# Re-ordering of vector and scalar work around the phase boundaries of the two attention layers, and direct production of the rounded exponentials in the second layer

A Trainium2 kernel in raw Bass, reviewed for correctness before it was run.

## The reference

~~~python
import numpy as np
import jax
import jax.numpy as jnp
def _softmax(x, axis=-1):
    return jax.nn.softmax(x, axis=axis)
def _gelu(x):
    return jax.nn.gelu(x, approximate=True)
def _silu(x):
    return jax.nn.silu(x)
def _sigmoid(x):
    return jax.nn.sigmoid(x)
def _layernorm(x, axis=-1, eps=1e-05):
    m = jnp.mean(x, axis=axis, keepdims=True)
    v = jnp.var(x, axis=axis, keepdims=True)
    return (x - m) / jnp.sqrt(v + eps)
def _scatter_add(tgt, idx, src, axis=0):
    return tgt.at[idx].add(src)
def _segment_sum(src, seg, n):
    return jax.ops.segment_sum(src, seg, n)
kernel_name = 'mk_adj_preln_d2_adj_r2_e0e623'
def setup_inputs(seed: int=0):
    np.random.seed(seed)
    _w = jnp.asarray
    def _rec_inputs():
        import jax
        import jax.numpy as jnp
        _gk = jax.random.key(seed)
        x = -0.0005963 + 1.001 * jax.random.normal(jax.random.fold_in(_gk, 1), (3327, 256), jnp.float32)
        _w = (1.0 + jnp.arange(3327, dtype=jnp.float32)) ** (-0.5)
        _w = _w / _w.mean()
        _pij = jnp.clip(0.00240457 * _w[:, None] * _w[None, :], 0.0, 1.0)
        _a = jax.random.uniform(jax.random.fold_in(_gk, 2), (3327, 3327)) < _pij
        _af = _a.astype(jnp.float32)
        adj = _af
        return (x, adj)
    x, adj = _rec_inputs()
    def _L0_gnn_setup():
        import jax, jax.numpy as jnp
        import numpy as np
        N = 3072
        D_IN = 256
        D_OUT = 256
        DENSITY = 0.005
        key = jax.random.key(seed)
        ks = jax.random.split(key, 12)
        x = jax.random.normal(ks[0], (N, D_IN), dtype=jnp.float32)
        adj_a = (jax.random.uniform(ks[1], (N, N)) < DENSITY).astype(jnp.float32)
        adj_b = (jax.random.uniform(ks[2], (N, N)) < DENSITY).astype(jnp.float32)
        W_sa = jax.random.normal(ks[3], (D_IN, D_OUT), dtype=jnp.float32) * (1.414 / np.sqrt(D_IN + D_OUT))
        a_sa = jax.random.normal(ks[4], (1, 2 * D_OUT), dtype=jnp.float32) * (1.414 / np.sqrt(1 + 2 * D_OUT))
        stdv = 1.0 / np.sqrt(D_OUT)
        W_gcnb = jax.random.uniform(ks[5], (D_IN, D_OUT), minval=-stdv, maxval=stdv, dtype=jnp.float32)
        b_gcnb = jax.random.uniform(ks[6], (D_OUT,), minval=-stdv, maxval=stdv, dtype=jnp.float32)
        s = 1.0 / np.sqrt(2 * D_IN)
        Wa = jax.random.uniform(ks[7], (1, 2 * D_IN), minval=-s, maxval=s, dtype=jnp.float32)
        ba = jax.random.uniform(ks[8], (1,), minval=-s, maxval=s, dtype=jnp.float32)
        Wb = jax.random.uniform(ks[9], (1, 2 * D_IN), minval=-s, maxval=s, dtype=jnp.float32)
        bb = jax.random.uniform(ks[10], (1,), minval=-s, maxval=s, dtype=jnp.float32)
        return {'x': x, 'adj_a': adj_a, 'adj_b': adj_b, 'W_sa': W_sa, 'a_sa': a_sa, 'W_gcnb': W_gcnb, 'b_gcnb': b_gcnb, 'Wa': Wa, 'ba': ba, 'Wb': Wb, 'bb': bb}
    _L0_gnn_all = _L0_gnn_setup()
    _L0_gnn_in = {k: v for k, v in _L0_gnn_all.items() if k in ('W_sa', 'a_sa', 'W_gcnb', 'b_gcnb', 'Wa', 'ba', 'Wb', 'bb')}
    del _L0_gnn_all
    def _L1_gnn_setup():
        import jax, jax.numpy as jnp
        import numpy as np
        N = 4096
        D_IN = 256
        D_OUT = 256
        NEG_BIG = -9000000000000000.0
        key = jax.random.key(seed)
        kx, ka, kw, kb, kn, ke = jax.random.split(key, 6)
        x = jax.random.normal(kx, (N, D_IN), dtype=jnp.float32)
        adj = (jax.random.uniform(ka, (N, N)) > 0.9).astype(jnp.float32)
        stdv = 1.0 / np.sqrt(D_OUT)
        weight = jax.random.uniform(kw, (D_IN, D_OUT), minval=-stdv, maxval=stdv, dtype=jnp.float32)
        bias = jax.random.uniform(kb, (D_OUT,), minval=-stdv, maxval=stdv, dtype=jnp.float32)
        node_w = jax.random.uniform(kn, (D_IN, 1), minval=-1.0, maxval=1.0, dtype=jnp.float32)
        stdv_e = 1.0 / np.sqrt(D_IN)
        edge_w = jax.random.uniform(ke, (D_IN, D_IN), minval=-stdv_e, maxval=stdv_e, dtype=jnp.float32)
        return {'x': x, 'adj': adj, 'weight': weight, 'bias': bias, 'node_w': node_w, 'edge_w': edge_w}
    _L1_gnn_all = _L1_gnn_setup()
    _L1_gnn_in = {k: v for k, v in _L1_gnn_all.items() if k in ('weight', 'bias', 'node_w', 'edge_w')}
    del _L1_gnn_all
    return {'x': x, 'adj': adj, 'L0_gnn_W_sa': _L0_gnn_in['W_sa'], 'L0_gnn_a_sa': _L0_gnn_in['a_sa'], 'L0_gnn_W_gcnb': _L0_gnn_in['W_gcnb'], 'L0_gnn_b_gcnb': _L0_gnn_in['b_gcnb'], 'L0_gnn_Wa': _L0_gnn_in['Wa'], 'L0_gnn_ba': _L0_gnn_in['ba'], 'L0_gnn_Wb': _L0_gnn_in['Wb'], 'L0_gnn_bb': _L0_gnn_in['bb'], 'L1_gnn_weight': _L1_gnn_in['weight'], 'L1_gnn_bias': _L1_gnn_in['bias'], 'L1_gnn_node_w': _L1_gnn_in['node_w'], 'L1_gnn_edge_w': _L1_gnn_in['edge_w']}
def reference(x, adj, L0_gnn_W_sa, L0_gnn_a_sa, L0_gnn_W_gcnb, L0_gnn_b_gcnb, L0_gnn_Wa, L0_gnn_ba, L0_gnn_Wb, L0_gnn_bb, L1_gnn_weight, L1_gnn_bias, L1_gnn_node_w, L1_gnn_edge_w):
    import jax
    import jax.numpy as jnp
    def _L0_gnn_ref(x, adj_a, adj_b, W_sa, a_sa, W_gcnb, b_gcnb, Wa, ba, Wb, bb):
        import jax, jax.numpy as jnp
        import numpy as np
        N = 3072
        D_IN = 256
        D_OUT = 256
        DENSITY = 0.005
        type_sum_a = adj_a @ x
        type_sum_b = adj_b @ x
        attn_a = jax.nn.sigmoid(jnp.concatenate([type_sum_a, x], axis=1) @ Wa.T + ba)
        attn_b = jax.nn.sigmoid(jnp.concatenate([type_sum_b, x], axis=1) @ Wb.T + bb)
        h = x @ W_sa
        Hd = h.shape[1]
        s_left = h @ a_sa[0, :Hd]
        s_right = h @ a_sa[0, Hd:]
        scores = s_left[:, None] + s_right[None, :]
        e = jnp.where(adj_a != 0, jnp.exp(-jax.nn.leaky_relu(scores, 0.01)), 0.0)
        attn = e / (jnp.sum(e, axis=1, keepdims=True) + 1e-05)
        x_a = attn @ h
        x_b = adj_b @ (x @ W_gcnb) + b_gcnb
        return jax.nn.sigmoid(attn_a * x_a + attn_b * x_b)
    def _L1_gnn_ref(x, adj, weight, bias, node_w, edge_w):
        import jax, jax.numpy as jnp
        import numpy as np
        N = 4096
        D_IN = 256
        D_OUT = 256
        NEG_BIG = -9000000000000000.0
        node_att = jax.nn.softmax(x @ node_w, axis=0)
        h = x @ edge_w
        e = h @ h.T
        e = jnp.where(adj > 0, e, NEG_BIG)
        edge_att = jax.nn.softmax(e, axis=1)
        combined_att = node_att * edge_att
        support = x @ weight
        output = adj * combined_att @ support
        return output + bias
    h = jnp.maximum(_layernorm(x, axis=-1), 0.0)
    x = x + _L0_gnn_ref(h, adj, adj, L0_gnn_W_sa, L0_gnn_a_sa, L0_gnn_W_gcnb, L0_gnn_b_gcnb, L0_gnn_Wa, L0_gnn_ba, L0_gnn_Wb, L0_gnn_bb)
    h = jnp.maximum(_layernorm(x, axis=-1), 0.0)
    x = x + _L1_gnn_ref(h, adj, L1_gnn_weight, L1_gnn_bias, L1_gnn_node_w, L1_gnn_edge_w)
    return x
_drawn_inputs = setup_inputs
def setup_inputs(seed=0):
    import zlib
    import numpy as np
    out = dict(_drawn_inputs(seed))
    spreads = {}
    factors = {'L0_gnn_a_sa': 8.0,
     'L0_gnn_b_gcnb': 8.0,
     'L0_gnn_Wa': 4.339,
     'L1_gnn_weight': 8.0,
     'L1_gnn_node_w': 8.0,
     'L1_gnn_edge_w': 8.0}
    for name, (base, spread) in spreads.items():
        noise = np.random.default_rng([zlib.crc32(name.encode()), seed]).standard_normal(out[name].shape)
        drawn = base * np.exp(spread * noise) if base else spread * noise
        out[name] = jnp.asarray(drawn.astype(out[name].dtype))
    for name, factor in factors.items():
        out[name] = (out[name] * factor).astype(out[name].dtype)
    return out
~~~

## The kernel before

This version passed the check below.

Parts that the change does not touch are left out, as marked.

~~~python
from contextlib import ExitStack
import concourse.bass as bass
from concourse import mybir
from concourse.alu_op_type import AluOpType as ALU
ACT = mybir.ActivationFunctionType
F32, F16, BF16, U32, I32 = mybir.dt.float32, mybir.dt.float16, mybir.dt.bfloat16, mybir.dt.uint32, mybir.dt.int32
X, XY = mybir.AxisListType.X, mybir.AxisListType.XY
P = 128
BANK = 512
H_SCALE = 16.0
W_TOP = 64.0
OUT_SCALE = 1.0 / 16.0
UNSCALE = 1.0 / (H_SCALE * W_TOP * OUT_SCALE)
G_SCALE = 1024.0
MASKED = 1.0e30
LN_EXP_SCALE = 8.317766166719343
EPS_LN, EPS_ATT = 1e-5, 1e-5
RSQRT_BITS = 1597463007.0
SA, GC, ED, WT, ND, SM = 0, 256, 512, 768, 1024, 1025
WCOLS = 1032
GROUPS = [(SA, 256), (GC, 256), (ED, 256), (WT, 256), (ND, 1), (SM, 6)]
SPLITS = [(ND, 7), (GC, 256), (SA, 256), (ED, 512)]
G_SA, G_GC, G_ED, G_WT, G_ND, G_SM = range(6)
U_R, U_L = SM + 4, SM + 5
def build(nc, x, adj, W_sa, a_sa, W_gcnb, b_gcnb, Wa, ba, Wb, bb, weight, bias, node_w, edge_w, out):
    N, D = x.shape
    KC = D // P
    T = -(-N // P)
    NP = T * P
    TAIL = N - (T - 1) * P
    assert D == 256 and T % 2 == 0 and 0 < TAIL < P
    CHUNKS = [(c, min(BANK, NP - c)) for c in range(0, NP, BANK)]
    NCH = len(CHUNKS)
    CV = D + 2
    BPB = BANK // P
    GROUPS_T = [(g, min(2 * BPB, T - g)) for g in range(0, T, 2 * BPB)]
    NG = len(GROUPS_T)
    X_PARTS = [(0, 6), (6, 6), (12, 6), (18, T - 18)]
    W_LOADS = 11
    SUP = 4
    RB = 4
    assert NG == 4
    assert NCH == 7
    PAIRS = T // 2
    SB = 4
    assert PAIRS % 2 == 1 and PAIRS > 2 * SB
    with ExitStack() as ctx:
        def sb(name, shape, dt=F32):
            return ctx.enter_context(nc.sbuf_tensor(name, shape, dt))
        def sem(name):
            return ctx.enter_context(nc.semaphore(name))
# ... lines 52 to 119 left out
        adj_turned = nc.dram_tensor("adj_turned", [T, P, NP], F16, kind="Internal").ap()
        sl_row = nc.dram_tensor("sl_row", [1, NP], F32, kind="Internal").ap()
        tb = [ctx.enter_context(nc.psum_tensor(f"turn{k}", [P, BANK], F32)) for k in range(4)]
        acc_a = [ctx.enter_context(nc.psum_tensor(f"acc_a{b}", [P, BANK], F32)) for b in range(2)]
        acc_b = [ctx.enter_context(nc.psum_tensor(f"acc_b{b}", [P, BANK], F32)) for b in range(2)]
# ... lines 125 to 217 left out
        def _(sp):
# ... lines 219 to 240 left out
            sp.wait_ge(sl_stored, 16)
            sp.dma_start(slb[:, :], sl_row[0, :].partition_broadcast(P)).then_inc(slb_ok, 16)
            sp.wait_ge(cast_ok, 2)
            load(3, 1)
# ... lines 245 to 274 left out
        def _(pool):
            nc.gpsimd.memset(ident[:, :], 0.0).then_inc(ident_ok, 1)
            nc.gpsimd.memset(adjr[:, :, N:NP], 0.0).then_inc(adj_pad, 1)
            pool.wait_ge(ident_ok, 1)
            nc.gpsimd.affine_select(out=ident[:, :], in_=ident[:, :], compare_op=ALU.not_equal, fill=1.0,
                                    base=0, pattern=[[-1, P]], channel_multiplier=1).then_inc(ident_ok, 1)
            pool.wait_ge(ident_ok, 2)
            nc.gpsimd.tensor_copy(ident16[:, :], ident[:, :]).then_inc(ident_ok, 1)
            pool.wait_ge(w_amax, len(GROUPS))
            nc.gpsimd.partition_all_reduce(amax_all[:, :], amax[:, :], P, bass.bass_isa.ReduceOp.max).then_inc(pool_sum, 1)
            pool.wait_ge(w_pow2, 1)
            for g, (c, w) in enumerate(GROUPS):
                nc.gpsimd.tensor_scalar(wall[:, :, c:c + w], wall[:, :, c:c + w], wscale[:, g:g + 1], 1.0,
                                        ALU.mult, ALU.mult).then_inc(w_scaled, 1)
            pool.wait_ge(w_scaled, len(GROUPS))
            for n, (c, w) in enumerate(SPLITS):
                nc.gpsimd.tensor_scalar(whi[:, :, c:c + w], wall[:, :, c:c + w], 1.0, 0.0, ALU.mult, ALU.add).then_inc(w_hi, 1)
                pool.wait_ge(w_hi, n + 1)
                nc.gpsimd.tensor_tensor(wlo[:, :, c:c + w], wall[:, :, c:c + w], whi[:, :, c:c + w],
                                        ALU.subtract).then_inc(w_split, 1)
            def cast(t, b, first=False):
                pool.wait_ge(adj_ready[b], 8 * (t - b) + 16)
                if not first:
                    pool.wait_ge(turn_mm, NG * t)
                carry(pool, pool_mark)
                nc.gpsimd.tensor_scalar(adj16[:, :], adjr[:, b, :], 1.0, 0.0, ALU.mult, ALU.add).then_inc(cast_ok, 1)
            pool.wait_ge(adj_pad, 1)
            cast(0, 0, True)
            pool.wait_ge(nmx_ok, 1)
            nc.gpsimd.partition_all_reduce(nmx_all, nmx, P, bass.bass_isa.ReduceOp.max).then_inc(pool_sum, 1)
            def low(t, b, first):
                pool.wait_ge(num_hi, t + 1)
                if not first:
                    pool.wait_ge(v_done, t - 1)
                nc.gpsimd.tensor_tensor(num[:, b, 1], chain_t[:, b], num[:, b, 0], ALU.subtract).then_inc(num_lo, 1)
            cast(1, 1)
            low(0, 0, True)
            cast(2, 0)
            low(1, 1, True)
            cast(3, 1)
            with pool.Fori(2, T - 3, 2) as t0:
                for b in range(2):
                    low(t0 + b, b, False)
                    cast(t0 + b + 2, b)
            low(T - 2, 0, False)
            low(T - 1, 1, False)
            pool.wait_ge(z_ok, T)
            nc.gpsimd.affine_select(out=nodes[:, T - 1:T], in_=nodes[:, T - 1:T], compare_op=ALU.is_gt,
                                    fill=-MASKED, base=TAIL, pattern=[[0, 1]], channel_multiplier=-1).then_inc(pool_sum, 1)
            pool.wait_ge(zmax_in, 1)
            nc.gpsimd.partition_all_reduce(zmax_all, zmax, P, bass.bass_isa.ReduceOp.max).then_inc(pool_sum, 1)
            pool.wait_ge(zexp_ok, 1)
            nc.gpsimd.partition_all_reduce(zsum_all, zsum, P, bass.bass_isa.ReduceOp.add).then_inc(pool_sum, 1)
            def low(t, u, par):
                pool.wait_ge(p_hi, t + 1)
                nc.gpsimd.tensor_tensor(num[:, u, 1], scores[par][:, :, u, :], num[:, u, 0], ALU.subtract).then_inc(p_lo, 1)
            for u in range(2):
                low(u, u, 0)
            with pool.Fori(1, PAIRS - 1, 2) as p0:
                for n in range(2):
                    for u in range(2):
                        low(2 * (p0 + n) + u, u, 1 - n)
        @block.scalar
        def _(act):
# ... lines 339 to 346 left out
            act.dma_start(bg[:, :], b_gcnb.partition_broadcast(P)).then_inc(b_loaded, 16)
            act.dma_start(bw[:, :], bias.partition_broadcast(P)).then_inc(b_loaded, 16)
            act.dma_start(bab[:, 0:1], ba.partition_broadcast(P)).then_inc(b_loaded, 16)
            act.dma_start(bab[:, 1:2], bb.partition_broadcast(P)).then_inc(b_loaded, 16)
            def norm(layer, t, b, first=False):
                if not first:
                    act.wait_ge(hn_turned, T * layer + t - RB + 1)
                nc.scalar.activation(hn[layer][:, b, :], xres[:, bass.ds(t, 1), :].squeeze(), ACT.Identity,
                                     bias=shift[:, bass.ds(t, 1)], scale=rstd[:, bass.ds(t, 1)]).then_inc(hn_done, 1)
            def high(layer, t, b):
                act.wait_ge(hn_turned, T * layer + t + 1)
# ... lines 358 to 362 left out
            LOOPED = (T - RB) // RB * RB
# ... lines 364 to 371 left out
            def y_high(t, b):
                act.wait_ge(y_mm, t + 1)
                nc.scalar.activation(y_hi[:, bass.ds(t, 1), 0:D].squeeze(), y_bank[b][:, 0:D], ACT.Copy,
                                     scale=OUT_SCALE).then_inc(y_hi_ok, 1)
            with act.Fori(0, T // RB * RB - RB + 1, RB) as t0:
                for b in range(RB):
# ... lines 378 to 380 left out
            act.wait_ge(g_ok, 1)
            nc.scalar.activation(gcol[:, :], sm[:, :, 4], ACT.Exp, bias=gbias, scale=-0.01).then_inc(gcol_ok, 1)
            nc.scalar.activation(eps_col[:, :], sm[:, :, 5], ACT.Exp, bias=gbias, scale=0.01).then_inc(gcol_ok, 1)
            act.wait_ge(gcol_ok, 3)
            def v_high(t, b):
                act.wait_ge(v_mm, t + 1)
                nc.scalar.activation(v_hi[:, bass.ds(t, 1), 0:D].squeeze(), v_bank[b][:, 0:D], ACT.Copy,
                                     scale=tmp_t[:, bass.ds(t, 1)]).then_inc(v_hi_ok, 1)
            def gate_tanh(t, b):
                act.wait_ge(gate_in, t + 1)
                nc.scalar.activation(tg[:, b, :], gates[:, b, :], ACT.Tanh, scale=0.5).then_inc(gate_out, 1)
            def mix_tanh(t, b):
                act.wait_ge(mix_in, t + 1)
                nc.scalar.activation(act_out[:, b, :], mix[:, b, :], ACT.Tanh, scale=0.5).then_inc(mix_out, 1)
            def expo(t, b):
                act.wait_ge(relu_ok, t + 1)
                nc.scalar.activation(chain[:, b, :], chain[:, b, :], ACT.Exp, scale=-0.99).then_inc(exp_ok, 1)
            def turned(t, b, g, early=False):
                act.wait_ge(turn_mm, NG * t + g + 1)
                if g == 0 and not early:
# ... lines 401 to 404 left out
                nc.scalar.activation(adj_t[:, b, m:m + n].rearrange("p t i -> p (t i)"), tb16[g][:, 0:n * P],
                                     ACT.Copy).then_inc(turn_out, 1)
            def numer_high(t, b, early=False):
                act.wait_ge(mask_ok, t + 1)
                if not early:
                    act.wait_ge(v_done, t - 1)
                nc.scalar.activation(num[:, b, 0], chain_t[:, b], ACT.Copy).then_inc(num_hi, 1)
            for t in range(RB):
                v_high(t, t)
            for g in range(NG):
                turned(0, 0, g, True)
            with act.Fori(RB, T // RB * RB - RB + 1, RB) as t0:
                for b in range(RB):
                    v_high(t0 + b, b)
            for t in range(T // RB * RB, T):
                v_high(t, t % RB)
            for g in range(NG):
                turned(1, 1, g, True)
            expo(0, 0)
            numer_high(0, 0, True)
            expo(1, 1)
            numer_high(1, 1, True)
            with act.Fori(2, T - 1, 2) as t0:
                for b in range(2):
                    t = t0 + b
                    gate_tanh(t - 2, b)
                    expo(t, b)
                    turned(t, b, 0)
                    turned(t, b, 1)
# ... lines 434 to 449 left out
            def support_high(t, b):
                act.wait_ge(supp_mm, t + 1)
                nc.scalar.activation(s_hi[:, bass.ds(t, 1), 0:D].squeeze(), acc_b[b][:, 0:D], ACT.Copy,
                                     scale=OUT_SCALE).then_inc(supp_hi, 1)
            with act.Fori(RB, LOOPED - RB + 1, RB) as t0:
                for b in range(RB):
# ... lines 456 to 465 left out
            def edge_high(k, c, w, par):
                for m in range(KC):
                    act.wait_ge(edge_mm, KC * k + m + 1)
                    nc.scalar.activation(eh_t[0][:, m, bass.ds(c, w)], edge_bank[par][m][:, 0:w], ACT.Copy,
                                         scale=OUT_SCALE).then_inc(edge_hi, 1)
            with act.Fori(0, NCH - 2, 2) as k0:
                for par in range(2):
                    edge_high(k0 + par, (k0 + par) * BANK, BANK, par)
            edge_high(NCH - 1, *CHUNKS[-1], 0)
            act.wait_ge(zneg_ok, 1)
            nc.scalar.activation(nodes[:, :], nodes[:, :], ACT.Exp, bias=zmax_all, accum_out=zsum).then_inc(zexp_ok, 1)
            def make_mask(q, par):
                act.wait_ge(raw_loaded[par], 8 * (q - par) + 16)
                nc.scalar.activation(mask_all[par], raw[par], ACT.Identity, bias=lowest, scale=MASKED).then_inc(mb_ok, 1)
            def numer(t, u, par):
                act.wait_ge(sub_ok, t + 1)
                nc.scalar.activation(scores[par][:, :, u, :], scores[par][:, :, u, :], ACT.Exp, bias=lnb,
                                     scale=l1scale).then_inc(expd, 1)
            def numer_hi(t, u, par, first=False):
                act.wait_ge(expd, t + 1)
                if not first:
                    act.wait_ge(o_mm, t - 1)
                nc.scalar.activation(num[:, u, 0], scores[par][:, :, u, :], ACT.Copy).then_inc(p_hi, 1)
            def store(t):
                act.wait_ge(o_ok, t + 1)
                act.dma_start(out[bass.ds(t * P, P), :], xres[:, bass.ds(t, 1), :].squeeze()).then_inc(stored, 16)
            def pair(p, par, first=False, masks_left=True):
                numer(2 * p, 0, par)
                numer_hi(2 * p, 0, par, first)
                numer(2 * p + 1, 1, par)
                if masks_left:
                    make_mask(p + 2, par)
                if not first:
                    store(2 * p - 2)
                numer_hi(2 * p + 1, 1, par, first)
                if not first:
                    store(2 * p - 1)
            make_mask(0, 0)
            make_mask(1, 1)
            pair(0, 0, first=True)
            with act.Fori(1, PAIRS - 3, 2) as p0:
                for n in range(2):
                    pair(p0 + n, 1 - n)
            pair(PAIRS - 2, 1, masks_left=False)
# ... lines 510 to 515 left out
        def _(vec):
# ... lines 517 to 529 left out
            def x_stats(n):
                t, m = X_PARTS[n]
                vec.wait_ge(x_loaded[n], 16 if n + 1 < len(X_PARTS) else 32)
                for b in range(m):
                    v.bn_stats(stats[:, t + b, :], xres[:, t + b, :]).then_inc(st_ok, 1)
# ... lines 535 to 537 left out
            for k in range(KC):
                for q, c in ((1, U_R), (0, U_L)):
                    v.tensor_tensor_reduce(out=scrap[:, q], in0=wall[:, k, SA:SA + D], in1=arow[:, q, :], scale=1.0,
                                           scalar=0.0, op0=ALU.mult, op1=ALU.add, accum_out=wall[:, k, c:c + 1]).then_inc(u_ok, 1)
                vec.wait_ge(u_ok, 2 * (k + 1))
            for g, (c, w) in enumerate(GROUPS):
                v.tensor_reduce(amax[:, g:g + 1], wall[:, :, c:c + w], XY, ALU.max,
                                apply_absolute_value=True).then_inc(w_amax, 1)
            x_stats(2)
            x_stats(3)
            def norm_stats(a, z):
                st = stats[:, a:z, :]
                me, te, va, rs, sh = (m[:, a:z] for m in (mean, tmp_n, var, rstd, shift))
                free(v.tensor_tensor(me, st[:, :, 1], st[:, :, 4], ALU.add))
                free(v.tensor_tensor(va, st[:, :, 2], st[:, :, 5], ALU.add))
                step(v.tensor_tensor(te, st[:, :, 1], st[:, :, 4], ALU.subtract))
                free(v.tensor_scalar(va, va, 1.0 / D, EPS_LN, ALU.mult, ALU.add))
                step(v.scalar_tensor_tensor(out=te, in0=te, scalar=0.25, in1=te, op0=ALU.mult, op1=ALU.mult))
                step(v.tensor_tensor(va, va, te, ALU.add))
                step(v.tensor_scalar(rs.bitcast(I32), va.bitcast(I32), -0.5, RSQRT_BITS, ALU.mult, ALU.add))
                for scale in (1.0, 1.0, H_SCALE):
                    step(v.scalar_tensor_tensor(out=te, in0=rs, scalar=-0.5 * scale, in1=rs, op0=ALU.mult, op1=ALU.mult))
                    step(v.tensor_tensor(te, te, va, ALU.mult))
                    step(v.scalar_tensor_tensor(out=rs, in0=te, scalar=1.5 * scale, in1=rs, op0=ALU.add, op1=ALU.mult))
                step(v.scalar_tensor_tensor(out=sh, in0=me, scalar=-0.5, in1=rs, op0=ALU.mult, op1=ALU.mult))
                v.nop().then_inc(norm_ok, 1)
            def rows_low(layer, t, b):
                vec.wait_ge(rows_hi, T * layer + t + 1)
                v.scalar_tensor_tensor(out=rows_t[:, 1, :, bass.ds(t * P, P)],
                                       in0=tb[b][:, 0:D].rearrange("p (k n) -> p k n", k=KC), scalar=0.0,
                                       in1=rows_t[:, 0, :, bass.ds(t * P, P)], op0=ALU.max,
                                       op1=ALU.subtract).then_inc(rows_lo, 1)
            vec.wait_ge(st_ok, T)
            norm_stats(0, T)
            vec.wait_ge(pool_sum, 1)
            step(v.tensor_scalar(amax_all[:, :], amax_all[:, :], 1e-30, None, ALU.max))
            step(v.tensor_scalar(pow2[:, :].bitcast(U32), amax_all[:, :].bitcast(U32), 0x7F800000, None, ALU.bitwise_and))
            step(v.reciprocal(wscale[:, :], pow2[:, :]))
            step(v.tensor_scalar(wscale[:, :], wscale[:, :], W_TOP, None, ALU.mult))
            v.nop().then_inc(w_pow2, 1)
            step(v.tensor_scalar(unsc[:, :], pow2[:, :], UNSCALE, None, ALU.mult))
            step(v.tensor_tensor(l1scale, unsc[:, G_ED:G_ED + 1], unsc[:, G_ED:G_ED + 1], ALU.mult))
            step(v.tensor_scalar(fac, unsc[:, G_SM:G_SM + 1], OUT_SCALE, None, ALU.mult))
            def small_row(k, c, w):
                vec.wait_ge(small_mm, k + 1)
                v.tensor_scalar(smr[:, bass.ds(c, w)], acc_a[0][0:6, 0:w], fac[0:6], None, ALU.mult).then_inc(small_out, 1)
            for t in range(BPB):
                rows_low(0, t, t % RB)
# ... lines 586 to 596 left out
            step(v.tensor_scalar(nmx, srmin, -1.0, None, ALU.mult))
            v.nop().then_inc(nmx_ok, 1)
            def y_low(t, b):
                vec.wait_ge(y_hi_ok, t + 1)
# ... lines 601 to 608 left out
            vec.wait_ge(pool_sum, 2)
            step(v.tensor_scalar(gbias, nmx_all, -0.01, None, ALU.mult))
            v.nop().then_inc(g_ok, 1)
            step(v.tensor_copy(srt[:, :], sm[:, :, 4]))
            step(v.tensor_scalar(sm[:, :, 0:2], sm[:, :, 0:2], wscale[:, G_SM:G_SM + 1], None, ALU.mult))
            step(v.tensor_copy(y_hi[:, :, D:D + 2], sm[:, :, 0:2]))
            step(v.tensor_tensor(y_lo[:, :, D:D + 2], sm[:, :, 0:2], y_hi[:, :, D:D + 2], ALU.subtract))
            v.nop().then_inc(cols_ok, 1)
            vec.wait_ge(gcol_ok, 2)
            step(v.tensor_scalar(tmp_t[:, :], gcol[:, :], OUT_SCALE, None, ALU.mult))
            v.nop().then_inc(gcol_ok, 1)
            def v_low(t, b):
                vec.wait_ge(v_hi_ok, t + 1)
                v.scalar_tensor_tensor(out=v_lo[:, bass.ds(t, 1), 0:D].squeeze(), in0=v_bank[b][:, 0:D],
                                       scalar=tmp_t[:, bass.ds(t, 1)], in1=v_hi[:, bass.ds(t, 1), 0:D].squeeze(),
                                       op0=ALU.mult, op1=ALU.subtract).then_inc(v_lo_ok, 1)
            with vec.Fori(0, T // RB * RB - RB + 1, RB) as t0:
                for b in range(RB):
                    v_low(t0 + b, b)
            for t in range(T // RB * RB, T):
                v_low(t, t % RB)
            FIN = 9
            def finish_a(t, b):
                vec.wait_ge(v_done, t + 1)
                v.scalar_tensor_tensor(out=gates[:, b, :], in0=acc_a[b][:, D:D + 2], scalar=unsc[:, G_SM:G_SM + 1],
                                       in1=rab[:, bass.ds(t, 1), :].squeeze(), op0=ALU.mult, op1=ALU.add).then_inc(gate_in, 1)
                v.tensor_scalar(den[:, b, 0:1], acc_b[b][:, D:D + 1], eps_col[:, bass.ds(t, 1)], None,
                                ALU.add).then_inc(fin, 1)
                v.scalar_tensor_tensor(out=mix[:, b, :], in0=acc_a[b][:, 0:D], scalar=unsc[:, G_GC:G_GC + 1],
                                       in1=bg[:, :], op0=ALU.mult, op1=ALU.add).then_inc(fin, 1)
                vec.wait_ge(fin, FIN * t + 1)
                v.reciprocal(den[:, b, 1:2], den[:, b, 0:1]).then_inc(fin, 1)
            def finish_b(t, b):
                vec.wait_ge(gate_out, t + 1)
                v.tensor_scalar(tg[:, b, :], tg[:, b, :], 0.5, 0.5, ALU.mult, ALU.add).then_inc(fin, 1)
                vec.wait_ge(fin, FIN * t + 4)
                v.tensor_scalar(den[:, b, 2:3], tg[:, b, 0:1], den[:, b, 1:2], fac, ALU.mult, ALU.mult).then_inc(fin, 1)
                v.tensor_scalar(mix[:, b, :], mix[:, b, :], tg[:, b, 1:2], None, ALU.mult).then_inc(fin, 1)
                vec.wait_ge(fin, FIN * t + 6)
                v.scalar_tensor_tensor(out=mix[:, b, :], in0=acc_b[b][:, 0:D], scalar=den[:, b, 2:3],
                                       in1=mix[:, b, :], op0=ALU.mult, op1=ALU.add).then_inc(mix_in, 1)
            def finish_c(t, b):
                vec.wait_ge(mix_out, t + 1)
                v.tensor_scalar(act_out[:, b, :], act_out[:, b, :], 0.5, 0.5, ALU.mult, ALU.add).then_inc(fin, 1)
                vec.wait_ge(fin, FIN * t + 7)
                xt = xres[:, bass.ds(t, 1), :].squeeze()
                v.tensor_tensor(xt, act_out[:, b, :], xt, ALU.add).then_inc(fin, 1)
                vec.wait_ge(fin, FIN * t + 8)
                v.bn_stats(stats[:, bass.ds(t, 1), :].squeeze(), xt).then_inc(fin, 1)
            def attend(t, b, early=False):
                if not early:
                    vec.wait_ge(num_lo, t - 1)
                v.tensor_tensor(chain_t[:, b], slb[:, bass.ds(t * P, P)].unsqueeze(1).broadcast_to([P, T, P]),
                                srt[:, :].unsqueeze(2).broadcast_to([P, T, P]), ALU.add).then_inc(sum_ok, 1)
                vec.wait_ge(sum_ok, t + 1)
                v.tensor_scalar(chain[:, b, :], chain[:, b, :], 0.0, None, ALU.max).then_inc(relu_ok, 1)
                if not early:
                    finish_a(t - 2, b)
                    finish_b(t - 2, b)
                    finish_c(t - 2, b)
                if early and b == 0:
                    columns()
                vec.wait_ge(exp_ok, t + 1)
                vec.wait_ge(turn_out, NG * (t + 1))
                v.tensor_tensor(chain_t[:, b], chain_t[:, b], adj_t[:, b], ALU.mult).then_inc(mask_ok, 1)
            def columns():
                step(v.tensor_scalar(gcol[:, :], gcol[:, :], G_SCALE, None, ALU.mult))
                step(v.tensor_copy(v_hi[:, :, D], gcol[:, :]))
                step(v.tensor_tensor(v_lo[:, :, D], gcol[:, :], v_hi[:, :, D], ALU.subtract))
                v.nop().then_inc(cols_ok, 1)
            vec.wait_ge(slb_ok, 16)
            attend(0, 0, True)
            vec.wait_ge(b_loaded, 16 * 4)
            for n in range(2):
                step(v.tensor_scalar(rab[:, :, n], sm[:, :, 2 + n], bab[:, n:n + 1], None, ALU.add))
            step(v.tensor_scalar(eps_col[:, :], eps_col[:, :], EPS_ATT * G_SCALE, None, ALU.mult))
            step(v.tensor_scalar(fac, unsc[:, G_SA:G_SA + 1], G_SCALE, None, ALU.mult))
            attend(1, 1, True)
            with vec.Fori(2, T - 1, 2) as t0:
                for b in range(2):
                    attend(t0 + b, b)
            vec.wait_ge(fin, FIN * (T - 2))
            norm_stats(0, T - 2)
            finish_a(T - 2, 0)
            finish_b(T - 2, 0)
            finish_c(T - 2, 0)
            vec.wait_ge(v_done, T)
            for t in range(RB):
                rows_low(1, t, t)
            finish_a(T - 1, 1)
            finish_b(T - 1, 1)
            finish_c(T - 1, 1)
            step(v.tensor_scalar(fac, unsc[:, G_ND:G_ND + 1], OUT_SCALE, None, ALU.mult))
            def support_low(t, b):
                vec.wait_ge(supp_hi, t + 1)
                v.tensor_scalar(nodes[:, bass.ds(t, 1)], acc_b[b][:, D:D + 1], fac, None, ALU.mult).then_inc(z_ok, 1)
                v.scalar_tensor_tensor(out=s_lo[:, bass.ds(t, 1), 0:D].squeeze(), in0=acc_b[b][:, 0:D],
                                       scalar=OUT_SCALE, in1=s_hi[:, bass.ds(t, 1), 0:D].squeeze(),
                                       op0=ALU.mult, op1=ALU.subtract).then_inc(supp_lo, 1)
            def rows_and_support(start, end):
                with vec.Fori(start, end - RB + 1, RB) as t0:
                    for b in range(RB):
                        rows_low(1, t0 + b, b)
                        support_low(t0 + b - SUP, (b - SUP) % 2)
            rows_and_support(RB, 3 * RB)
            vec.wait_ge(fin, FIN * T)
            norm_stats(T - 2, T)
            rows_and_support(3 * RB, T // RB * RB)
            for t in range(T // RB * RB, T + SUP):
                if t < T:
                    rows_low(1, t, t % RB)
                support_low(t - SUP, (t - SUP) % 2)
            def edge_low(k, c, w, par):
                for m in range(KC):
                    vec.wait_ge(edge_hi, KC * k + m + 1)
                    v.scalar_tensor_tensor(out=eh_t[1][:, m, bass.ds(c, w)], in0=edge_bank[par][m][:, 0:w],
                                           scalar=OUT_SCALE, in1=eh_t[0][:, m, bass.ds(c, w)], op0=ALU.mult,
                                           op1=ALU.subtract).then_inc(edge_lo, 1)
            with vec.Fori(0, NCH - 2, 2) as k0:
                for par in range(2):
                    edge_low(k0 + par, (k0 + par) * BANK, BANK, par)
            edge_low(NCH - 1, *CHUNKS[-1], 0)
            step(v.memset(s_hi[:, :, D:CV], 1.0))
            step(v.memset(s_lo[:, :, D:CV], 0.0))
            v.nop().then_inc(ones_ok, 1)
            vec.wait_ge(pool_sum, 3)
            step(v.tensor_reduce(zmax, nodes[:, :], X, ALU.max))
            v.nop().then_inc(zmax_in, 1)
            vec.wait_ge(pool_sum, 4)
            step(v.tensor_scalar(zmax_all, zmax_all, -1.0, None, ALU.mult))
            v.nop().then_inc(zneg_ok, 1)
            vec.wait_ge(pool_sum, 5)
            step(v.reciprocal(zinv, zsum_all))
            step(v.tensor_scalar(nodes[:, :], nodes[:, :], zinv, unsc[:, G_WT:G_WT + 1], ALU.mult, ALU.mult))
            F1 = 3
            def scan(p, par, c, first=False):
                if c == 0:
                    vec.wait_ge(mb_ok, p + 1)
                    if not first:
                        vec.wait_ge(p_lo, 2 * p - 2)
                vec.wait_ge(sc_mm, PAIRS * p + c + 1)
                v.tensor_tensor(scores[par][:, 2 * c:2 * c + 2],
                                sc_bank[c % SB][:, :].rearrange("p (m u i) -> p m u i", u=2, i=P),
                                masks[par][:, 2 * c:2 * c + 2], ALU.add).then_inc(scan_ok, 1)
            def top(p, par):
                vec.wait_ge(mxt_mm, p + 1)
                v.tensor_reduce(negm[:, par, :], mx_bank[:, :].rearrange("p (u n) -> p u n", u=2), X, ALU.max,
                                negate=True).then_inc(negm_ok, 1)
            def off(p, par, u):
                vec.wait_ge(bc_mm, p + 1)
                v.tensor_tensor(scores[par][:, :, u, :], scores[par][:, :, u, :],
                                bc_bank[:, u * P:(u + 1) * P].unsqueeze(1).broadcast_to([P, T, P]), ALU.add).then_inc(sub_ok, 1)
            def biggest(p, par, c, first=False):
                vec.wait_ge(scan_ok, PAIRS * p + c + 1)
# ... lines 763 to 766 left out
                chunk = [scores[par][:, 2 * n:2 * n + 2].rearrange("p m u i -> p (m u i)") for n in (0, c)]
                v.tensor_tensor(run_max, chunk[0] if c == 1 else run_max, chunk[1], ALU.max).then_inc(mx_ok, 1)
            def keep(par, u):
                v.tensor_scalar(den[:, u, 3:4], negm[:, par, u:u + 1], 0.5 * MASKED, None, ALU.is_lt).then_inc(keep_ok, 1)
            def finish(t, b):
                vec.wait_ge(o_mm, t + 1)
                v.reciprocal(den[:, b, 0:1], acc_b[b][:, D:D + 1]).then_inc(fin1, 1)
                vec.wait_ge(fin1, F1 * t + 1)
# ... lines 775 to 779 left out
                v.scalar_tensor_tensor(out=mix[:, b, :], in0=acc_b[b][:, 0:D], scalar=den[:, b, 1:2], in1=xt,
                                       op0=ALU.mult, op1=ALU.add).then_inc(fin1, 1)
                vec.wait_ge(fin1, F1 * t + 3)
                v.tensor_tensor(xt, mix[:, b, :], bw[:, :], ALU.add).then_inc(o_ok, 1)
            def pair(p, par, first=False, last=False):
                for c in range(PAIRS):
# ... lines 786 to 818 left out
        def _(pe):
# ... lines 820 to 839 left out
            for n in range(BPB):
                row_turn(0, BPB + n, n % RB)
            pe.wait_ge(w_split, 1)
            small_rows(0, *CHUNKS[0], True)
            with pe.Fori(2, NCH - 1) as k:
# ... lines 845 to 855 left out
            def project_rest(banks, c, done, read):
# ... lines 857 to 859 left out
                for t in range(T // RB * RB, T):
                    project(t, banks[t % RB], c, done, read)
            pe.wait_ge(w_split, 2)
            for t in range(RB):
                project(t, y_bank[t], GC, y_mm, y_lo_ok, True)
# ... lines 865 to 902 left out
            def tile0(t, b, last=False):
# ... lines 904 to 908 left out
                attend(t, b, last)
            pe.wait_ge(w_split, 3)
            for t in range(RB):
                project(t, v_bank[t], SA, v_mm, v_lo_ok, True)
# ... lines 913 to 938 left out
            for t in range(RB, 2 * RB):
                row_turn(1, t, t % RB)
            pe.wait_ge(w_split, len(SPLITS))
            pe.wait_ge(mix_in, T)
            for t in range(RB):
# ... lines 944 to 952 left out
            def edge(k, c, w, par, first=False):
                for m in range(KC):
                    if not first:
                        pe.wait_ge(edge_lo, KC * (k - 2) + m + 1)
                    split_product(pe, edge_bank[par][m][:, 0:w], wcols(ED + m * P, P),
                                  [[rows_t[:, q, j, bass.ds(c, w)] for j in range(KC)] for q in range(2)]).then_inc(edge_mm, 1)
            edge(0, 0, BANK, 0, first=True)
            edge(1, BANK, BANK, 1, first=True)
            with pe.Fori(2, NCH - 2, 2) as k0:
                for par in range(2):
                    edge(k0 + par, (k0 + par) * BANK, BANK, par)
            edge(NCH - 1, *CHUNKS[-1], 0)
            pe.wait_ge(edge_lo, KC * NCH)
            pe.wait_ge(supp_lo, T)
            pe.wait_ge(ones_ok, 1)
            def score(p, c, first=False):
                if c >= SB or not first:
                    pe.wait_ge(scan_ok, PAIRS * p + c - SB + 1 if c >= SB else PAIRS * p - PAIRS + max(range(c, PAIRS, SB)) + 1)
                for n in range(2):
                    m = 2 * c + n
                    mm = split_product(pe, sc_bank[c % SB][:, n * 2 * P:(n + 1) * 2 * P],
                                       [[eh_t[q][:, j, m * P:(m + 1) * P] for j in range(KC)] for q in range(2)],
                                       [[eh_t[q][:, j, bass.ds(p * 2 * P, 2 * P)] for j in range(KC)] for q in range(2)])
                mm.then_inc(sc_mm, 1)
            def turn_max(p, first=False):
                pe.wait_ge(mx_ok, (PAIRS - 1) * (p + 1))
                if not first:
                    pe.wait_ge(negm_ok, p)
                for n in range(2):
# ... lines 982 to 993 left out
            ROW_STEPS = [(0, s, m) for m in range(T) for s in (s_hi, s_lo)] + [(1, s_hi, m) for m in range(T)]
            def rows_out(pair_no, u, start, end, first=False):
                t = 2 * pair_no + u
                for n in range(start, end):
                    if n == 0:
                        pe.wait_ge(p_hi, t + 1)
                        if not first:
                            pe.wait_ge(fin1, F1 * (t - 1))
# ... lines 1002 to 1006 left out
                if end == 3 * T:
                    mm.then_inc(o_mm, 1)
            def pair(p, par, first=False, second=False, last=False):
                for c in range(PAIRS):
# ... lines 1011 to 1031 left out
_INS = ['x', 'adj', 'L0_gnn_W_sa', 'L0_gnn_a_sa', 'L0_gnn_W_gcnb', 'L0_gnn_b_gcnb', 'L0_gnn_Wa', 'L0_gnn_ba',
        'L0_gnn_Wb', 'L0_gnn_bb', 'L1_gnn_weight', 'L1_gnn_bias', 'L1_gnn_node_w', 'L1_gnn_edge_w']
def kernel(**inputs):
# ... lines 1035 to 1040 left out
    for name in _INS:
        a = _np.ascontiguousarray(inputs[name])
        arrays[f"in_{name}"] = a
        args.append(nc.dram_tensor(f"in_{name}", a.shape, _mybir.dt.from_np(a.dtype), kind="ExternalInput").ap())
    out = nc.dram_tensor("out_x", inputs['x'].shape, _mybir.dt.float32, kind="ExternalOutput").ap()
# ... lines 1046 to 1049 left out
~~~

## The change

The change fills idle time at the hand-overs between phases. The first tile's score sum, relu and exponential move into the projection of the values. The last two tiles' norm statistics become a generator whose steps are interleaved with the row and support work, and the ones/zeros columns of the support are written before the support phase. In the second layer, ScalarE writes the rounded exponential straight from the scores and then the fp32 exponential in place, so no copy has to wait on a finished exponential.

~~~diff
--- before.py
+++ after.py
@@ -325,9 +325,9 @@
             nc.gpsimd.partition_all_reduce(zmax_all, zmax, P, bass.bass_isa.ReduceOp.max).then_inc(pool_sum, 1)
             pool.wait_ge(zexp_ok, 1)
             nc.gpsimd.partition_all_reduce(zsum_all, zsum, P, bass.bass_isa.ReduceOp.add).then_inc(pool_sum, 1)
             def low(t, u, par):
-                pool.wait_ge(p_hi, t + 1)
+                pool.wait_ge(expd, t + 1)
                 nc.gpsimd.tensor_tensor(num[:, u, 1], scores[par][:, :, u, :], num[:, u, 0], ALU.subtract).then_inc(p_lo, 1)
             for u in range(2):
                 low(u, u, 0)
             with pool.Fori(1, PAIRS - 1, 2) as p0:
@@ -412,16 +412,19 @@
             for t in range(RB):
                 v_high(t, t)
             for g in range(NG):
                 turned(0, 0, g, True)
-            with act.Fori(RB, T // RB * RB - RB + 1, RB) as t0:
-                for b in range(RB):
-                    v_high(t0 + b, b)
+            def v_highs(start, end):
+                with act.Fori(start, end - RB + 1, RB) as t0:
+                    for b in range(RB):
+                        v_high(t0 + b, b)
+            v_highs(RB, 5 * RB)
+            expo(0, 0)
+            v_highs(5 * RB, T // RB * RB)
             for t in range(T // RB * RB, T):
                 v_high(t, t % RB)
             for g in range(NG):
                 turned(1, 1, g, True)
-            expo(0, 0)
             numer_high(0, 0, True)
             expo(1, 1)
             numer_high(1, 1, True)
             with act.Fori(2, T - 1, 2) as t0:
@@ -476,29 +479,27 @@
             nc.scalar.activation(nodes[:, :], nodes[:, :], ACT.Exp, bias=zmax_all, accum_out=zsum).then_inc(zexp_ok, 1)
             def make_mask(q, par):
                 act.wait_ge(raw_loaded[par], 8 * (q - par) + 16)
                 nc.scalar.activation(mask_all[par], raw[par], ACT.Identity, bias=lowest, scale=MASKED).then_inc(mb_ok, 1)
-            def numer(t, u, par):
+            def numer(t, u, par, first=False):
                 act.wait_ge(sub_ok, t + 1)
+                if not first:
+                    act.wait_ge(o_mm, t - 1)
+                nc.scalar.activation(num[:, u, 0], scores[par][:, :, u, :], ACT.Exp, bias=lnb,
+                                     scale=l1scale).then_inc(p_hi, 1)
+                act.wait_ge(p_hi, t + 1)
                 nc.scalar.activation(scores[par][:, :, u, :], scores[par][:, :, u, :], ACT.Exp, bias=lnb,
                                      scale=l1scale).then_inc(expd, 1)
-            def numer_hi(t, u, par, first=False):
-                act.wait_ge(expd, t + 1)
-                if not first:
-                    act.wait_ge(o_mm, t - 1)
-                nc.scalar.activation(num[:, u, 0], scores[par][:, :, u, :], ACT.Copy).then_inc(p_hi, 1)
             def store(t):
                 act.wait_ge(o_ok, t + 1)
                 act.dma_start(out[bass.ds(t * P, P), :], xres[:, bass.ds(t, 1), :].squeeze()).then_inc(stored, 16)
             def pair(p, par, first=False, masks_left=True):
-                numer(2 * p, 0, par)
-                numer_hi(2 * p, 0, par, first)
-                numer(2 * p + 1, 1, par)
+                numer(2 * p, 0, par, first)
                 if masks_left:
                     make_mask(p + 2, par)
                 if not first:
                     store(2 * p - 2)
-                numer_hi(2 * p + 1, 1, par, first)
+                numer(2 * p + 1, 1, par, first)
                 if not first:
                     store(2 * p - 1)
             make_mask(0, 0)
             make_mask(1, 1)
@@ -544,24 +545,31 @@
                 v.tensor_reduce(amax[:, g:g + 1], wall[:, :, c:c + w], XY, ALU.max,
                                 apply_absolute_value=True).then_inc(w_amax, 1)
             x_stats(2)
             x_stats(3)
-            def norm_stats(a, z):
+            def norm_steps(a, z):
                 st = stats[:, a:z, :]
                 me, te, va, rs, sh = (m[:, a:z] for m in (mean, tmp_n, var, rstd, shift))
                 free(v.tensor_tensor(me, st[:, :, 1], st[:, :, 4], ALU.add))
                 free(v.tensor_tensor(va, st[:, :, 2], st[:, :, 5], ALU.add))
                 step(v.tensor_tensor(te, st[:, :, 1], st[:, :, 4], ALU.subtract))
+                yield
                 free(v.tensor_scalar(va, va, 1.0 / D, EPS_LN, ALU.mult, ALU.add))
                 step(v.scalar_tensor_tensor(out=te, in0=te, scalar=0.25, in1=te, op0=ALU.mult, op1=ALU.mult))
                 step(v.tensor_tensor(va, va, te, ALU.add))
+                yield
                 step(v.tensor_scalar(rs.bitcast(I32), va.bitcast(I32), -0.5, RSQRT_BITS, ALU.mult, ALU.add))
                 for scale in (1.0, 1.0, H_SCALE):
                     step(v.scalar_tensor_tensor(out=te, in0=rs, scalar=-0.5 * scale, in1=rs, op0=ALU.mult, op1=ALU.mult))
+                    yield
                     step(v.tensor_tensor(te, te, va, ALU.mult))
                     step(v.scalar_tensor_tensor(out=rs, in0=te, scalar=1.5 * scale, in1=rs, op0=ALU.add, op1=ALU.mult))
+                    yield
                 step(v.scalar_tensor_tensor(out=sh, in0=me, scalar=-0.5, in1=rs, op0=ALU.mult, op1=ALU.mult))
                 v.nop().then_inc(norm_ok, 1)
+            def norm_stats(a, z):
+                for _ in norm_steps(a, z):
+                    pass
             def rows_low(layer, t, b):
                 vec.wait_ge(rows_hi, T * layer + t + 1)
                 v.scalar_tensor_tensor(out=rows_t[:, 1, :, bass.ds(t * P, P)],
                                        in0=tb[b][:, 0:D].rearrange("p (k n) -> p k n", k=KC), scalar=0.0,
@@ -616,16 +624,30 @@
             v.nop().then_inc(cols_ok, 1)
             vec.wait_ge(gcol_ok, 2)
             step(v.tensor_scalar(tmp_t[:, :], gcol[:, :], OUT_SCALE, None, ALU.mult))
             v.nop().then_inc(gcol_ok, 1)
+            def sums(t, b):
+                v.tensor_tensor(chain_t[:, b], slb[:, bass.ds(t * P, P)].unsqueeze(1).broadcast_to([P, T, P]),
+                                srt[:, :].unsqueeze(2).broadcast_to([P, T, P]), ALU.add).then_inc(sum_ok, 1)
+            def relu(t, b):
+                vec.wait_ge(sum_ok, t + 1)
+                v.tensor_scalar(chain[:, b, :], chain[:, b, :], 0.0, None, ALU.max).then_inc(relu_ok, 1)
             def v_low(t, b):
                 vec.wait_ge(v_hi_ok, t + 1)
                 v.scalar_tensor_tensor(out=v_lo[:, bass.ds(t, 1), 0:D].squeeze(), in0=v_bank[b][:, 0:D],
                                        scalar=tmp_t[:, bass.ds(t, 1)], in1=v_hi[:, bass.ds(t, 1), 0:D].squeeze(),
                                        op0=ALU.mult, op1=ALU.subtract).then_inc(v_lo_ok, 1)
-            with vec.Fori(0, T // RB * RB - RB + 1, RB) as t0:
-                for b in range(RB):
-                    v_low(t0 + b, b)
+            def v_lows(start, end):
+                with vec.Fori(start, end - RB + 1, RB) as t0:
+                    for b in range(RB):
+                        v_low(t0 + b, b)
+            v_lows(0, 2 * RB)
+            vec.wait_ge(slb_ok, 16)
+            vec.wait_ge(w_split, len(SPLITS))
+            sums(0, 0)
+            v_lows(2 * RB, 4 * RB)
+            relu(0, 0)
+            v_lows(4 * RB, T // RB * RB)
             for t in range(T // RB * RB, T):
                 v_low(t, t % RB)
             FIN = 9
             def finish_a(t, b):
@@ -657,12 +679,11 @@
                 v.bn_stats(stats[:, bass.ds(t, 1), :].squeeze(), xt).then_inc(fin, 1)
             def attend(t, b, early=False):
                 if not early:
                     vec.wait_ge(num_lo, t - 1)
-                v.tensor_tensor(chain_t[:, b], slb[:, bass.ds(t * P, P)].unsqueeze(1).broadcast_to([P, T, P]),
-                                srt[:, :].unsqueeze(2).broadcast_to([P, T, P]), ALU.add).then_inc(sum_ok, 1)
-                vec.wait_ge(sum_ok, t + 1)
-                v.tensor_scalar(chain[:, b, :], chain[:, b, :], 0.0, None, ALU.max).then_inc(relu_ok, 1)
+                if not (early and b == 0):
+                    sums(t, b)
+                    relu(t, b)
                 if not early:
                     finish_a(t - 2, b)
                     finish_b(t - 2, b)
                     finish_c(t - 2, b)
@@ -675,9 +696,8 @@
                 step(v.tensor_scalar(gcol[:, :], gcol[:, :], G_SCALE, None, ALU.mult))
                 step(v.tensor_copy(v_hi[:, :, D], gcol[:, :]))
                 step(v.tensor_tensor(v_lo[:, :, D], gcol[:, :], v_hi[:, :, D], ALU.subtract))
                 v.nop().then_inc(cols_ok, 1)
-            vec.wait_ge(slb_ok, 16)
             attend(0, 0, True)
             vec.wait_ge(b_loaded, 16 * 4)
             for n in range(2):
                 step(v.tensor_scalar(rab[:, :, n], sm[:, :, 2 + n], bab[:, n:n + 1], None, ALU.add))
@@ -698,8 +718,10 @@
             finish_a(T - 1, 1)
             finish_b(T - 1, 1)
             finish_c(T - 1, 1)
             step(v.tensor_scalar(fac, unsc[:, G_ND:G_ND + 1], OUT_SCALE, None, ALU.mult))
+            v.memset(s_hi[:, :, D:CV], 1.0).then_inc(ones_ok, 1)
+            v.memset(s_lo[:, :, D:CV], 0.0).then_inc(ones_ok, 1)
             def support_low(t, b):
                 vec.wait_ge(supp_hi, t + 1)
                 v.tensor_scalar(nodes[:, bass.ds(t, 1)], acc_b[b][:, D:D + 1], fac, None, ALU.mult).then_inc(z_ok, 1)
                 v.scalar_tensor_tensor(out=s_lo[:, bass.ds(t, 1), 0:D].squeeze(), in0=acc_b[b][:, 0:D],
@@ -709,12 +731,18 @@
                 with vec.Fori(start, end - RB + 1, RB) as t0:
                     for b in range(RB):
                         rows_low(1, t0 + b, b)
                         support_low(t0 + b - SUP, (b - SUP) % 2)
-            rows_and_support(RB, 3 * RB)
+            rows_and_support(RB, 2 * RB)
             vec.wait_ge(fin, FIN * T)
-            norm_stats(T - 2, T)
-            rows_and_support(3 * RB, T // RB * RB)
+            steps = norm_steps(T - 2, T)
+            for t in range(2 * RB, 4 * RB):
+                rows_low(1, t, t % RB)
+                next(steps, None)
+                support_low(t - SUP, (t - SUP) % 2)
+            for _ in steps:
+                pass
+            rows_and_support(4 * RB, T // RB * RB)
             for t in range(T // RB * RB, T + SUP):
                 if t < T:
                     rows_low(1, t, t % RB)
                 support_low(t - SUP, (t - SUP) % 2)
@@ -727,11 +755,8 @@
             with vec.Fori(0, NCH - 2, 2) as k0:
                 for par in range(2):
                     edge_low(k0 + par, (k0 + par) * BANK, BANK, par)
             edge_low(NCH - 1, *CHUNKS[-1], 0)
-            step(v.memset(s_hi[:, :, D:CV], 1.0))
-            step(v.memset(s_lo[:, :, D:CV], 0.0))
-            v.nop().then_inc(ones_ok, 1)
             vec.wait_ge(pool_sum, 3)
             step(v.tensor_reduce(zmax, nodes[:, :], X, ALU.max))
             v.nop().then_inc(zmax_in, 1)
             vec.wait_ge(pool_sum, 4)
@@ -963,9 +988,9 @@
                     edge(k0 + par, (k0 + par) * BANK, BANK, par)
             edge(NCH - 1, *CHUNKS[-1], 0)
             pe.wait_ge(edge_lo, KC * NCH)
             pe.wait_ge(supp_lo, T)
-            pe.wait_ge(ones_ok, 1)
+            pe.wait_ge(ones_ok, 2)
             def score(p, c, first=False):
                 if c >= SB or not first:
                     pe.wait_ge(scan_ok, PAIRS * p + c - SB + 1 if c >= SB else PAIRS * p - PAIRS + max(range(c, PAIRS, SB)) + 1)
                 for n in range(2):
~~~

## The check

The check is the build for the chip, then a run in the instruction-level simulator with its race detector on. The run must end, and the outputs must be finite and agree with the reference within bounds. The ways it can end:

A. it passes
B. a data race: two accesses to the same memory (SBUF, PSUM or DRAM) that nothing orders, a PSUM bank conflict among them
C. a semaphore race: a wait that different increments can meet, or an increment or clear that is not ordered with a wait and can change what the wait sees
D. deadlock or hang: instructions wait on each other for ever, whether the build finds the cycle, the simulator stops, or the run times out
E. NaN or inf turns up in an output or on the way
F. wrong values: finite, but they differ from the reference by more than the check allows
G. a read of memory that was never written or still holds another tile's data, or an access out of bounds
H. the build refuses the kernel: no space, an operand or instruction that the hardware rules do not allow, or a check of the builder such as low-precision accumulation
I. the chip stops the program with an error

## The review, before the run

Sizes: N = 3327, so T = 26, PAIRS = 13, NCH = 7, `T // RB * RB` = 24 and LOOPED = 20.

**Layer 1 exponentials.**
- ScalarE writes `num[:, u, 0]` and increments `p_hi`. It then waits `p_hi >= t + 1` and overwrites `scores`, incrementing `expd`. The in-place write is therefore ordered after the first read.
- Pool now waits `expd >= t + 1`. That implies `p_hi >= t + 1`, so both its operands are complete.
- Reuse of `num[:, u, *]` is guarded by `act.wait_ge(o_mm, t - 1)`, which comes before both writes. Pool inherits it through `expd`.
- `scan` rewrites `scores[par]` only after `p_lo >= 2 * p - 2`, which covers pair p-2.
- Both roundings start from the same fp32 exponential, so hi plus lo is unchanged.

**Mask reuse.** `make_mask(p + 2, par)` now follows `sub_ok >= 2p + 1` instead of 2p + 2. The first `off` of pair p needs `bc_mm`. That follows the transposed maximum, which needs all 12 `mx_ok` increments of the pair, and those need every `scan_ok`. All reads of `masks[par]` are therefore over.

**Order in `pair`.** The second exponential now sits behind `store(2 * p - 2)`. The old `numer_hi(2p + 1)`, which released `p_hi`, sat there too. No visible engine needs `expd` sooner, so no new cycle appears.

**Early first tile.**
- VectorE: v_low 0–7, waits, `sums(0, 0)`, v_low 8–15, `relu`, v_low 16–25.
- ScalarE: v_high 0–19, `expo(0, 0)`, v_high 20–25.
- With four banks, v_high(19) needs v_low(15), which precedes `relu`. v_low(16) needs v_high(16), which precedes `expo`. There is no circular wait.
- `slb_ok` comes from the small rows, and `w_split` reaches 4 before Pool's `cast(0)`. Neither needs later v tiles.
- `attend(0, 0, True)` skips the sum and relu exactly once, so `sum_ok` and `relu_ok` still count T.

**Aliasing of `chain`.** This place deserves the least trust, because the allocations are not shown. `sums(0, 0)` now writes `chain[:, 0]` while TensorE still reads `rows_t`, `whi` and `wlo` for tiles 8–25.
- The new `vec.wait_ge(w_split, len(SPLITS))` indicates that `chain` shares bytes with `wall`, whose last reader is that split.
- `wall` and layer 0's `rows_t` are live together. Half a `chain` is 13,312 bytes, so it cannot hold `wall` and also be the whole `rows_t`.
- `hn[0]` and the small rows are finished by the `rows_hi` and `slb_ok` chains.

**Ones columns.**
- The memsets of `s_hi`/`s_lo[:, :, D:CV]` now come after `vec.wait_ge(v_done, T)`, so any y or v buffer sharing the space has been read.
- Concurrent `support_high` and `support_low` writes cover `0:D`, which are disjoint bytes. Interleaved disjoint access by two engines already occurs on `scores[..., u, :]`.
- Two increments meet `pe.wait_ge(ones_ok, 2)`.

**Norm generator.**
- It has 2 + 3·2 = 8 yields, and the static loop over t = 8..15 calls `next` eight times. The trailing `for _ in steps` emits `shift` and `norm_ok`.
- Each segment before a yield ends in `step`, so order inside the chain is kept.
- `norm_ok` now follows rows_low(15) and support_low(11).
- ScalarE should need it only for norm(24), with high(20), after its loop to t = 19. The `hn` ring depth and LOOPED support this.
- rows_low(15) needs norm(15), and support_low(11) needs rows up to 11; neither waits on norm(24).
- `fin` totals 9 per tile, so `FIN * T` is reached.

**Loop bounds.** v_highs gives 4, 8, 12, 16 and then 20. v_lows gives 0, 4 / 8, 12 / 16, 20. rows_and_support gives 4, then the static 8–15, then 16, 20. Two loops have a single trip, which should be legal. No index is missed or repeated.

**Residual risks.** These are a hidden alias of `chain`, a hidden consumer of an older ordering, or a name clash on `steps`. PSUM accesses and bank order are unchanged.

Chances: A 83%, B 6%, C 1%, D 3%, E 1%, F 2%, G 1%, H 2.5%, I 0.5%.

Forecast: A

## The result

The version passed the check.

## Which parts matter

Each of these was run through the same check:

- the change without its part at lines 480 to 500 (from `def numer(t, u, par):`) of the kernel before: failed with a data race ("RaceCondition: Single-core race (core 0) / READ(ehl) without proper synchronization with prior op WRITE(ehl) which is Activation instruction #422, but this READ is only synchronized with Activation instructions through #421. / Prior Instruction I-1005 : ACT Activation wait:S[expd]>=1 out=[dt.float16@ehl_set:[[13312, 128], [1, 3328]]] in=[dt.float32@chain_set:[[6656, 128], [256, 26], [1, 128]], 0, 1, 0] func=ActivationFunctionType.Copy  update:S[p_hi]++1")
- the change without its part at lines 661 to 702 (from `v.tensor_tensor(chain_t[:, b], slb[:, bass.ds(t * P, P)].unsqueeze(1).`) of the kernel before: failed with a data race ("RaceCondition: Single-core race (core 0) / READ(chain) without proper synchronization with prior op WRITE(chain) which is DVE instruction #165, but this READ is only synchronized with DVE instructions through #160. / Prior Instruction I-1761 : DVE TensorTensor wait:S[slb_ok]>=16 out=[dt.float32@chain_set:[[6656, 128], [1, 3328]]] in=[dt.float32@slb_set:[[3328, 128], [0, 26], [1, 128]], dt.float32@srt_set:[[26, 128], [1, 26], [0, 128]]] op=AluOpType.add  update:S[sum_ok]++1")

## Why

The change moves several dependencies at once, and two of the moves consist of parts that only hold together. For each of the two, a run with a part left out shows one half failing without the other.

**Rounded exponentials of layer 1.** GpSimd subtracts `num[:, u, 0]` from `scores` and now waits on `pool.wait_ge(expd, t + 1)` instead of `p_hi`.
- This is sound only because ScalarE's order was reversed with it. It writes `num[:, u, 0]` with `.then_inc(p_hi, 1)`, waits `act.wait_ge(p_hi, t + 1)`, then overwrites `scores` with `.then_inc(expd, 1)`. So `expd` now completes last and covers both operands.
- With the ScalarE part left out, `expd` comes from the exponential and the Copy into `num` follows it. That run failed with a race on `ehl`. The prior writer is the Copy with `wait:S[expd]>=1` and `update:S[p_hi]++1`, and the read is ordered only through Activation #421, while the Copy is #422. The reader is not printed. GpSimd's `low` fits, because TensorE's `rows_out` has its own `pe.wait_ge(p_hi, t + 1)`.
- The inner `p_hi` wait keeps the in-place exponential behind the first read of `scores`. Dropping it was not run.
- The low part is the fp32 exponential minus the high part, so the sum survives any small difference between the two evaluations.

**Early sum and relu of tile 0.** `sums(0, 0)` and `relu(0, 0)` now run among the `v_low` trips, and `if not (early and b == 0):` keeps `attend(0, 0, True)` from repeating them.
- With the `attend` part left out, the sum is written twice. The range left out, lines 661 to 702, also takes in the removal of the old `slb_ok` wait and the two early memsets, so that run would have lacked the `ones_ok` increments as well; the race reported is the one on `chain`. The failing run names a DVE add into `chain` with `wait:S[slb_ok]>=16`, read by something ordered only through DVE #160 while the add is #165.
- The printed wait fits the second sum, which directly follows the old `vec.wait_ge(slb_ok, 16)`; the early one has a `w_split` wait between. A later wait such as `sum_ok >= 1` is already met by the first sum, so it orders nothing against the second. Which instruction read is not printed.
- The counts of `sum_ok` and `relu_ok` would also end one too high.

**Interleaving of `expo(0, 0)`.** On VectorE, `relu(0, 0)` follows `v_low(15)`. On ScalarE, `expo(0, 0)` follows `v_high(19)`, and `v_high(20)` comes after it. With four banks `v_high(19)` needs `v_low(15)`, which lies before the relu, so no circle arises. Other split points were not run.

**Ones and zeros columns.** Each memset now increments `ones_ok`, and the wait became `pe.wait_ge(ones_ok, 2)`. Taken alone, a threshold left at 1 would ask for only the first memset's increment. `pe.wait_ge(supp_lo, T)`, just before it, already waits for later VectorE instructions, so whether that would have failed is open (not run).

**Norm generator.** It has 2 + 3·2 = 8 yields. Tiles 8 to 15 make eight `next` calls, and `for _ in steps` emits `shift` and `norm_ok`. Each segment before a yield ends in `step`. Omitting the trailing loop would leave out `norm_ok` (not run).

**Not settled.** The allocations and the definitions of `step` and `free` are left out above. The first failing message shows that the `scores` that this Copy reads lie in `chain`. Why `vec.wait_ge(w_split, len(SPLITS))` is needed, and what else shares bytes with `chain`, is not shown by any run. The pass shows only that the orders as written are sufficient in the simulator.

## On a chip

The pass leaves open the real values of `ACT.Exp`: the Trainium skill's "ScalarE: Activation LUTs" gives `exp` a generation budget of 400 ULP and measures up to 165 ULP on [1,2), and nothing shown says how the simulator evaluates it. The high/low split itself does not depend on that, since the code computes the low part by subtraction.

## The review in hindsight

The forecast was right. The deciding step was following `expd` through ScalarE's new order: "That implies `p_hi >= t + 1`, so both its operands are complete." The run without the ScalarE part fails with a race that fits the same GpSimd wait under the old order, so this was the correct thing to check. The remark that `attend(0, 0, True)` skips the sum and relu exactly once was the other essential point, and the second run, in which the skip is missing, fails with a race on `chain`.

One weak spot is the choice of least-trusted place. The review gave it to a possible alias of `chain` with `wall`, inferred from the `w_split` wait; no run confirms or refutes that alias. The runs that failed concern the two paired edits, which the review treated as closed with little said about what the halves would do apart. The numeric argument was also weaker than it could be: the low part is a difference, so equal exponentials are not needed.

## What to carry to other kernels

When a wait is moved from one semaphore to another, check which of the two increments comes last in the producer's program order, and whether a wait stands between the two instructions, as `act.wait_ge(p_hi, t + 1)` does here. A wait on `expd` was safe with one order of the two activations and a race with the other.

When an instruction is hoisted out of a shared helper, check that the helper no longer issues it for that call. A duplicate write can leave later waits met by the first increment, and a reader behind such a wait is then not ordered by it with the second write.

This also holds within one engine: the Trainium skill's "VectorE: DVE Perf Modes" says that its drain does not make a same-engine read after write safe.
